# A change to a kernel

A Trainium2 kernel in Tile for eight cores. Each change is traced through the code before it is run; then its result is given, and at the end why.

## The inputs

From the reference program:

~~~python
kernel_name = 'mk_adaln_ffn_d1_seqx_r8_534d3f'
~~~

The reference program's inputs, by name, type and shape, before any split over the cores:

~~~text
x: bfloat16 [128, 32, 512]
cond_512: bfloat16 [128, 64]
L0_cond_weights: bfloat16 [4, 32, 32, 3]
L0_cond_biases: bfloat16 [4, 32]
L0_cond_mod_w: bfloat16 [4, 32, 64]
L0_cond_mod_b: bfloat16 [4, 32]
L0_ffn_gate_w: bfloat16 [16, 512]
L0_ffn_bias: bfloat16 [16]
L0_ffn_Wg: bfloat16 [16, 256, 512]
L0_ffn_Wu: bfloat16 [16, 256, 512]
L0_ffn_Wd: bfloat16 [16, 512, 256]
L0_ffn_Sg: bfloat16 [256, 512]
L0_ffn_Su: bfloat16 [256, 512]
L0_ffn_Sd: bfloat16 [512, 256]
~~~

## The kernel

This version passes the check below.

~~~python
from concourse import mybir
import concourse.bass as bass
A3 = ("core_a", "core_b", "hbm")
BF = mybir.dt.bfloat16
F32 = mybir.dt.float32
FR = mybir.dt.float32r
U32 = mybir.dt.uint32
AF = mybir.ActivationFunctionType
OP = mybir.AluOpType
AX = mybir.AxisListType
NE = 16
PW = [1920, 1536, 1536, 1536]
def input_shard_spec():
    return {
        "x": (A3, None, None),
        "cond_512": (A3, None),
        "L0_ffn_Wg": (("core_a", "core_b"), "hbm", None),
        "L0_ffn_Wu": (("core_a", "core_b"), "hbm", None),
        "L0_ffn_Wd": (("core_a", "core_b"), "hbm", None),
        "L0_ffn_Sg": ("hbm", ("core_a", "core_b")),
        "L0_ffn_Su": ("hbm", ("core_a", "core_b")),
        "L0_ffn_Sd": (A3, None),
    }
def kernel(tc, ins, outs):
    nc = tc.nc
    PS = bass.MemoryType.PSUM
    S = 1.0 / float((32 * 9) ** 0.5)
    groups = [list(range(8))]
    with tc.tile_pool(name="w", bufs=1) as wp, \
         tc.tile_pool(name="psA", bufs=4, space=PS) as psA:
        every = [wp.tile([128, 8, w], BF, name=f"every{i}") for i, w in enumerate(PW)]
        ident = wp.tile([128, 128], F32, name="ident")
        identb = wp.tile([128, 128], BF, name="identb")
        xb = wp.tile([128, 4, 512], BF, name="xb")
        hTb = wp.tile([128, 4, 512], BF, name="hTb")
        cwT = wp.tile([16, 512], BF, name="cwT")
        sel = wp.tile([16, 16, 128], BF, name="sel")
        ext = wp.tile([1, 16], mybir.dt.int32, name="ext")
        ms = tc.manual_schedule(engines={mybir.EngineType.PE, mybir.EngineType.DVE, mybir.EngineType.Activation, mybir.EngineType.Pool})
        ms.__enter__()
        nc.vector.memset(ident[:], 1.0)
        nc.gpsimd.affine_select(out=ident[:], in_=ident[:], pattern=[[-1, 128]], base=0,
                                channel_multiplier=1, compare_op=OP.is_equal, fill=0.0)
        nc.vector.tensor_copy(identb[:], ident[:])
        pe = nc.tensor
        def tok(ap, n):
            return ap.shape_from_register(pe.shape_register(2 * n - 2)) if n else ap
        def wide(ap, n):
            return ap.shape_from_register(pe.shape_register(2 * n - 1)) if n else ap
        def wd(n, a):
            if n == 0:
                return every[0][:, :, 1792 + a * 64:1856 + a * 64]
            i, j = divmod(n - 1, 4)
            return every[i][:, 2 * j:2 * j + 2, 1024 + a * 256:1280 + a * 256]
        def wgu(n, m, a, kt):
            if n == 0:
                return every[0][:, kt * 2 + a, 1536 + m * 128:1664 + m * 128]
            i, j = divmod(n - 1, 4)
            lo = m * 512 + kt * 128
            return every[i][:, 2 * j + a, lo:lo + 128]
        ring = []
        rk = [0]
        def nxt():
            rk[0] += 1
            return ring[rk[0] % 4]
        def gate_up(n, pool):
            res = []
            for a in range(2):
                pgu = []
                for m in range(2):
                    p = nxt()
                    for kt in range(4):
                        nc.tensor.matmul(tok(p[:], n), wgu(n, m, a, kt), tok(hTb[:, kt, :], n), start=(kt == 0), stop=(kt == 3))
                    pgu.append(p)
                sg = pool.tile([128, 512], BF, name=f"sg{n == 0}", bufs=3 if n else 2)
                nc.scalar.activation(sg[:], pgu[0][:], AF.Silu)
                res.append((sg, pgu[1]))
            return res
        def gate_mult(n, pool, cwb, res):
            z = []
            for a, (sg, pu) in enumerate(res):
                zt = pool.tile([128, 512], BF, name=f"z{a}{n == 0}", bufs=7 if n else 1)
                if n > 0:
                    z0 = pool.tile([128, 512], BF, name=f"y{a}", bufs=2)
                    nc.vector.tensor_tensor(out=z0[:], in0=pu[:], in1=sg[:], op=OP.mult)
                    eng = nc.gpsimd if a else nc.vector
                    eng.tensor_tensor(out=zt[:], in0=z0[:], in1=cwb[:], op=OP.mult)
                else:
                    nc.vector.tensor_tensor(out=zt[:], in0=pu[:], in1=sg[:], op=OP.mult)
                z.append(zt)
            return z
        with tc.tile_pool(name="c", bufs=1) as cp, \
             tc.tile_pool(name="psB", bufs=2, space=PS) as psB, \
             tc.tile_pool(name="psC", bufs=2, space=PS) as psC:
            pk = [0]
            def ps(dt=F32, shape=(128, 512)):
                pk[0] += 1
                if pk[0] % 3 == 0:
                    return psB.tile(list(shape), dt, name="pb", tag="b")
                return psA.tile(list(shape), dt, name="pa", tag="a")
            mwn = cp.tile([128, 64], BF, name="mwn")
            condn = cp.tile([16, 64], BF, name="condn")
            mbn = cp.tile([8, 4, 32], BF, name="mbn")
            wn = cp.tile([128, 4, 96], BF, name="wn")
            gwn = cp.tile([16, 512], BF, name="gwn")
            gbb = cp.tile([128, 16], BF, name="gbb")
            rawS = cp.tile([128, 2, 128], BF, name="rawS")
            rawSd = cp.tile([64, 256], BF, name="rawSd")
            raw = [cp.tile([128, 2, 512], BF, name=f"raw{e}", tag=f"raw{e}") for e in range(4)]
            rawd = [cp.tile([128, 2, 256], BF, name=f"rawd{e}") for e in range(4)]
            def wload(e, q):
                for m, nm in enumerate("gu"):
                    q.dma_start(out=raw[e][:, m, :], in_=ins["L0_ffn_W" + nm][e, :, :])
                q.dma_start(out=rawd[e][:], in_=ins["L0_ffn_Wd"][e, :, :].rearrange("(q p) i -> p q i", q=2))
            xv = ins["x"][:, :, :].rearrange("(g b) c l -> (b c) g l", g=4)
            for q in range(4):
                (nc.sync, nc.scalar)[q % 2].dma_start(out=wn[32 * q:32 * q + 32, :, :],
                                                      in_=ins["L0_cond_weights"][:, :, :, :].rearrange("l o c k -> o l (c k)"))
            nc.gpsimd.dma_start(out=mwn[:], in_=ins["L0_cond_mod_w"][:, :, :].rearrange("l c k -> (l c) k"))
            nc.gpsimd.dma_start(out=condn[:], in_=ins["cond_512"][:, :])
            nc.gpsimd.dma_start(out=mbn[0:4, :, :], in_=ins["L0_cond_mod_b"][:, :].unsqueeze(1).to_broadcast([4, 4, 32]))
            nc.gpsimd.dma_start(out=mbn[4:8, :, :], in_=ins["L0_cond_biases"][:, :].unsqueeze(1).to_broadcast([4, 4, 32]))
            wload(0, nc.sync)
            nc.gpsimd.dma_start(out=rawS[:, 0, :], in_=ins["L0_ffn_Sg"][:, :])
            nc.gpsimd.dma_start(out=rawS[:, 1, :], in_=ins["L0_ffn_Su"][:, :])
            nc.gpsimd.dma_start(out=rawSd[:], in_=ins["L0_ffn_Sd"][:, :])
            for h in range(2):
                nc.sync.dma_start(out=xb[:, 2 * h:2 * h + 2], in_=xv[:, 2 * h:2 * h + 2])
            for e in range(1, 4):
                wload(e, nc.sync)
            nc.sync.dma_start(out=gwn[:], in_=ins["L0_ffn_gate_w"][:, :])
            nc.sync.dma_start(out=gbb[:], in_=ins["L0_ffn_bias"][:].unsqueeze(0).to_broadcast([128, 16]))
            warm = cp.tile([1, 1], F32, name="warm")
            nc.vector.memset(warm[:], 1.0)
            nc.scalar.sqrt(warm[:], warm[:])
            mine = [cp.tile([128, w], BF, name=f"mine{i}") for i, w in enumerate(PW)]
            def transposes(i):
                def one(blocks, lo, n, k):
                    pt = ps(BF, [128, 8, 128])
                    for j, src in enumerate(blocks):
                        nc.tensor.transpose(pt[:, j, :n], src, identb[0:n, 0:n])
                    dst = mine[i][:, lo:lo + len(blocks) * n].rearrange("p (j n) -> p j n", n=n)
                    if k:
                        nc.scalar.copy(dst, pt[:, :len(blocks), :n])
                    else:
                        nc.vector.tensor_copy(dst, pt[:, :len(blocks), :n])
                one([raw[i][:, m, k * 128:k * 128 + 128] for m in range(2) for k in range(4)], 0, 128, 1)
                one([rawd[i][:, q, a * 128:a * 128 + 128] for a in range(2) for q in range(2)], 1024, 128, 0)
                if i == 0:
                    one([rawS[:, m, :] for m in range(2)], 1536, 128, 0)
                    one([rawSd[:, a * 128:a * 128 + 128] for a in range(2)], 1792, 64, 0)
            hot = cp.tile([128, 512], BF, name="hot")
            nc.gpsimd.memset(hot[:], 0.0)
            def heat(n):
                p = ps()
                for _ in range(n):
                    nc.tensor.matmul(p[:], identb[:], hot[:], start=True, stop=True)
            heat(10)
            mask4 = cp.tile([128, 4], F32, name="mask4")
            nc.vector.tensor_reduce(out=mask4[:], in_=ident[:].rearrange("p (b c) -> p b c", b=4), axis=AX.X, op=OP.add)
            wv = wn[:].rearrange("p l (c k) -> p l k c", k=3)
            wsq = cp.tile([128, 4, 32, 3], F32, name="wsq")
            ssq = cp.tile([128, 4, 32], F32, name="ssq")
            comp = cp.tile([128, 2, 6, 32], F32, name="comp")
            nc.gpsimd.memset(comp[:], 0.0)
            NB = cp.tile([128, 16, 128], F32, name="NB", tag="NB")
            W2 = cp.tile([128, 6, 128], FR, name="W2")
            def spread(dst, src, eng):
                for b in range(4):
                    o = dst[:, :, b * 32:b * 32 + 32]
                    if eng is nc.scalar:
                        nc.scalar.activation(o, src, AF.Copy, scale=mask4[:, b:b + 1])
                    else:
                        eng.tensor_scalar(out=o, in0=src, scalar1=mask4[:, b:b + 1], scalar2=None, op0=OP.mult)
            def composite(j, l, f):
                for kk, bl in enumerate((0.125, 0.375, 0.375, 0.125)):
                    sl = comp[:, j, kk:kk + 3, :]
                    nc.vector.scalar_tensor_tensor(out=sl, in0=wv[:, l], scalar=bl * f, in1=sl, op0=OP.mult, op1=OP.add)
            W1 = cp.tile([128, 3, 128], FR, name="W1")
            W3 = cp.tile([128, 3, 128], FR, name="W3")
            W4 = cp.tile([128, 6, 128], FR, name="W4")
            WQ = cp.tile([128, 4, 128], F32, name="WQ")
            def flip(dst, j0, n, eng):
                pw = ps(F32, [128, 4, 128])
                for j in range(n):
                    nc.tensor.transpose(pw[:, j, :], NB[:, j0 + j, :], ident[:])
                if eng is nc.scalar:
                    nc.scalar.copy(dst, pw[:, 0:n, :])
                else:
                    nc.vector.tensor_copy(dst, pw[:, 0:n, :])
            pm = psC.tile([128, 512], F32, name="pm")
            pmb = pm[:].bitcast(BF)
            mwT = cp.tile([64, 4, 4, 32], BF, name="mwT")
            condT = cp.tile([64, 16], BF, name="condT")
            mbT = cp.tile([128, 8], F32, name="mbT")
            nc.tensor.transpose(pmb[0:64, 0:128], mwn[:], identb[:])
            nc.tensor.transpose(pmb[0:64, 128:144], condn[:], identb[0:16, 0:16])
            nc.scalar.copy(mwT[:], pmb[0:64, 0:128].rearrange("k (l c) -> k l c", l=4).unsqueeze(2).to_broadcast([64, 4, 4, 32]))
            nc.vector.tensor_copy(condT[:], pmb[0:64, 128:144])
            spread(NB[:, 0:3], wv[:, 0], nc.vector)
            pst = psC.tile([128, 4, 4, 4], F32, name="pst", tag="pm")
            for l in range(4):
                nc.tensor.matmul(pst[:, l].rearrange("p g b -> p (g b)"), mwT[:, l].rearrange("k r c -> k (r c)"), condT[:], start=True, stop=True)
            nc.tensor.transpose(pmb[:, 256:264], mbn[:].rearrange("p a c -> p (a c)"), identb[0:8, 0:8])
            nc.vector.tensor_copy(mbT[:], pmb[:, 256:264])
            nc.scalar.activation(wsq[:].rearrange("p l c k -> p (l c k)"), wn[:].rearrange("p l f -> p (l f)"), AF.Square)
            stm = cp.tile([128, 4, 4, 4], F32, name="stm")
            st = cp.tile([128, 4, 4], F32, name="st")
            nc.vector.tensor_tensor(out=stm[:].rearrange("p l g b -> p (l g) b"), in0=pst[:].rearrange("p l g b -> p (l g) b"),
                                    in1=mask4[:].unsqueeze(1).to_broadcast([128, 16, 4]), op=OP.mult)
            nc.vector.tensor_reduce(out=st[:], in_=stm[:], axis=AX.X, op=OP.add)
            nc.vector.tensor_tensor(out=st[:], in0=st[:], in1=mbT[:, 0:4].unsqueeze(2).to_broadcast([128, 4, 4]), op=OP.add)
            G = range(4)
            B01 = [cp.tile([128, 2, 514], FR, name=f"B01{g}", tag=f"Ba{g}") for g in G]
            B2 = [cp.tile([128, 2, 514], FR, name=f"B2{g}") for g in G]
            for t in B01 + B2:
                nc.gpsimd.memset(t[:, :, 0:514:513].bitcast(F32), 0.0)
            def scale_in(g):
                if g % 2:
                    nc.scalar.activation(B01[g][:, 0, 1:513], xb[:, g], AF.Identity, scale=st[:, 0, g:g + 1])
                else:
                    nc.vector.tensor_scalar(out=B01[g][:, 0, 1:513], in0=xb[:, g], scalar1=st[:, 0, g:g + 1], scalar2=None, op0=OP.mult)
            st2 = cp.tile([128, 4, 4], F32, name="st2")
            nc.vector.tensor_tensor(out=st2[:], in0=st[:], in1=st[:], op=OP.mult)
            flip(W1[:], 0, 3, nc.scalar)
            heat(6)
            nc.vector.tensor_reduce(out=ssq[:], in_=wsq[:], axis=AX.X, op=OP.add)
            spread(NB[:, 3:7], ssq[:], nc.vector)
            flip(WQ[:], 3, 4, nc.scalar)
            heat(4)
            spread(NB[:, 7:10], wv[:, 2], nc.gpsimd)
            transposes(0)
            pd = psC.tile([128, 4, 4], F32, name="pd", tag="pm")
            for l in range(4):
                nc.tensor.matmul(pd[:, l, :], WQ[:, l, :], st2[:, l, :], start=True, stop=True)
            D = cp.tile([128, 4, 4], F32, name="D")
            nc.vector.tensor_scalar(out=D[:], in0=pd[:], scalar1=1e-8 / (S * S), scalar2=None, op0=OP.add)
            nc.scalar.sqrt(D[:], D[:])
            nc.vector.reciprocal(D[:], D[:])
            scale_in(0)
            scale_in(1)
            sc = cp.tile([128, 3, 4], F32, name="sc")
            bi = cp.tile([128, 3, 4], F32, name="bi")
            ed = cp.tile([128, 4], F32, name="ed")
            def tt(o, a, b, op=OP.mult):
                nc.vector.tensor_tensor(out=o, in0=a, in1=b, op=op)
            tt(sc[:, 0], D[:, 0], D[:, 1])
            tt(sc[:, 1], st[:, 1], st[:, 2])
            tt(sc[:, 2], D[:, 2], st[:, 3])
            nc.vector.tensor_scalar(out=bi[:, 0], in0=D[:, 1], scalar1=mbT[:, 4:5], scalar2=None, op0=OP.mult)
            nc.vector.tensor_scalar(out=bi[:, 1], in0=st[:, 2], scalar1=mbT[:, 5:6], scalar2=2.0, op0=OP.mult, op1=OP.mult)
            nc.vector.tensor_scalar(out=bi[:, 2], in0=st[:, 3], scalar1=mbT[:, 6:7], scalar2=None, op0=OP.mult)
            nc.vector.tensor_scalar(out=ed[:], in0=bi[:, 1], scalar1=-0.125, scalar2=None, op0=OP.mult)
            heat(4)
            composite(0, 1, 2.0)
            spread(W2[:], comp[:, 0], nc.scalar)
            scale_in(2)
            scale_in(3)
            cctx = tc.collective(replica_groups=groups, shared_outs=[e[:] for e in every], sems=4)
            cc = cctx.__enter__()
            def gather(i):
                if i:
                    transposes(i)
                cc.remote_dma_broadcast_einops(every[i][:], mine[i][:], remote_sem=cc.sems[i], repeat="R p f -> S p R f")
            gather(0)
            cnt = [0]
            def evac(out, p, scale, bias):
                cnt[0] += 1
                if cnt[0] % 2:
                    nc.scalar.activation(out, p, AF.Identity, bias=bias, scale=scale)
                else:
                    nc.vector.tensor_scalar(out=out, in0=p, scalar1=scale, scalar2=bias, op0=OP.mult, op1=OP.add)
            def conv(taps):
                p = ps()
                for j, (w, r) in enumerate(taps):
                    nc.tensor.matmul(p[:], w, r, start=(j == 0), stop=(j == len(taps) - 1))
                return p
            for g in G:
                p = conv([(W1[:, k, :], B01[g][:, 0, k:k + 512]) for k in range(3)])
                evac(B01[g][:, 1, 1:513], p[:], sc[:, 0, g:g + 1], bi[:, 0, g:g + 1])
            flip(W3[:], 7, 3, nc.scalar)
            composite(1, 3, 1.0)
            spread(NB[:, 10:16], comp[:, 1], nc.gpsimd)
            gather(1)
            for g in G:
                b1 = B01[g][:, 1]
                for q in range(2):
                    p = conv([(W2[:, q, :], b1[:, 2:514]), (W2[:, 2 + q, :], b1[:, 1:513]), (W2[:, 4 + q, :], b1[:, 0:512])])
                    evac(B2[g][:, q, 1:513], p[:], sc[:, 1, g:g + 1], bi[:, 1, g:g + 1])
                bf = B2[g][:].rearrange("p a c -> p (a c)")[:, 1:1028:1025]
                nc.vector.tensor_scalar(out=bf, in0=bf.bitcast(F32), scalar1=ed[:, g:g + 1], scalar2=None, op0=OP.add)
            flip(W4[:, 0:3], 10, 3, nc.scalar)
            flip(W4[:, 3:6], 13, 3, nc.vector)
            gather(2)
            B3 = [cp.tile([128, 2, 514], FR, name=f"B3{g}", tag=f"Ba{g}") for g in G]
            for t in B3:
                nc.gpsimd.memset(t[:, :, 0:514:513].bitcast(F32), 0.0)
            for g in G:
                b2 = B2[g]
                p = conv([(W3[:, 1, :], b2[:, 0, 1:513]), (W3[:, 0, :], b2[:, 1, 0:512]), (W3[:, 2, :], b2[:, 1, 1:513])])
                evac(B3[g][:, 0, 1:513], p[:], sc[:, 2, g:g + 1], bi[:, 2, g:g + 1])
                p = conv([(W3[:, 0, :], b2[:, 0, 1:513]), (W3[:, 1, :], b2[:, 1, 1:513]), (W3[:, 2, :], b2[:, 0, 2:514])])
                evac(B3[g][:, 1, 1:513], p[:], sc[:, 2, g:g + 1], bi[:, 2, g:g + 1])
            gather(3)
            for i in range(4):
                cc.wait_inc(cc.sems[i], 16, acquire=[every[i][:]])
            cctx.__exit__(None, None, None)
            nc.scalar.activation(warm[:], D[0:1, 0, 0:1], AF.Sigmoid)
            gwT = cp.tile([128, 4, 16], FR, name="gwT")
            pg = psC.tile([128, 512], F32, name="pg", tag="pm")
            pgb = pg[:].bitcast(BF)
            for kt in range(4):
                nc.tensor.transpose(pgb[:, kt * 16:kt * 16 + 16], gwn[:, kt * 128:kt * 128 + 128], identb[0:16, 0:16])
            nc.vector.tensor_copy(gwT[:].rearrange("p a b -> p (a b)"), pgb[:, 0:64])
            nc.vector.tensor_copy(sel[:], ident[0:16, 0:16].unsqueeze(2).to_broadcast([16, 16, 128]))
            sig = cp.tile([128, 4, 16], F32, name="sig")
            score = cp.tile([128, 4, 20], F32, name="score")
            rest = cp.tile([128, 4, 20], F32, name="rest")
            picked = cp.tile([128, 4, 16], F32, name="picked")
            used = cp.tile([128, 4, 16], BF, name="used")
            cw = cp.tile([128, 4, 16], BF, name="cw")
            top = cp.tile([128, 4, 8], F32, name="top")
            nc.gpsimd.memset(score[:, :, 16:20], -1e30)
            ones = cp.tile([128, 1], BF, name="ones")
            nc.gpsimd.memset(ones[:], 1.0)
            hh = cp.tile([128, 4, 512], F32, name="hh", tag="NB")
            pl = psC.tile([128, 4, 16], F32, name="pl", tag="pm")
            def last_conv(g):
                p = conv([(W4[:, t, :], B3[g][:, t % 2, t // 2:t // 2 + 512]) for t in range(6)])
                evac(hh[:, g], p[:], D[:, 3, g:g + 1], mbT[:, 7:8])
            def to_tokens(g):
                pT = ps(F32, [128, 4, 128])
                for kt in range(4):
                    nc.tensor.transpose(pT[:, kt, :], hh[:, g, kt * 128:kt * 128 + 128], ident[:])
                hTr = cp.tile([128, 4, 128], FR, name="hTr", tag=f"raw{g}")
                nc.scalar.copy(hTr[:], pT[:])
                nc.vector.tensor_copy(hTb[:, :, g * 128:g * 128 + 128], pT[:])
                return hTr
            def logits(g, hTr):
                for kt in range(4):
                    nc.tensor.matmul(pl[:, g], hTr[:, kt, :], gwT[:, kt, :], start=(kt == 0), stop=(kt == 3))
            last_conv(0)
            last_conv(1)
            last_conv(2)
            hr = [to_tokens(0)]
            last_conv(3)
            hr.append(to_tokens(1))
            hr.append(to_tokens(2))
            logits(0, hr[0])
            logits(1, hr[1])
            hr.append(to_tokens(3))
            logits(2, hr[2])
            logits(3, hr[3])
            nc.scalar.activation(sig[:], pl[:], AF.Sigmoid)
            ring.extend(psA.tile([128, 512], F32, name=f"ring{k}", tag="a") for k in range(4))
            gs = gate_up(0, wp)
            tt(score[:, :, 0:16], sig[:], gbb[:].unsqueeze(1).to_broadcast([128, 4, 16]), OP.add)
            for g in G:
                nc.vector.max(out=top[:, g, :], in_=score[:, g, 0:16])
            nc.vector.memset(top[:, :, 4:8], -1e30)
            den = cp.tile([128, 4], F32, name="den")
            nc.vector.tensor_reduce(out=den[:], in_=top[:, :, 0:4], axis=AX.X, op=OP.add)
            for g in G:
                nc.vector.match_replace(out=rest[:, g], in_to_replace=top[:, g, :], in_values=score[:, g], imm_value=0.0)
            nc.vector.tensor_scalar(out=den[:], in0=den[:], scalar1=1e-20, scalar2=None, op0=OP.add)
            nc.vector.reciprocal(den[:], den[:])
            tt(picked[:], score[:, :, 0:16], rest[:, :, 0:16], OP.subtract)
            tt(cw[:], picked[:], den[:].unsqueeze(2).to_broadcast([128, 4, 16]))
            nc.vector.tensor_scalar(out=used[:], in0=picked[:], scalar1=0.0, scalar2=None, op0=OP.not_equal)
            pcw = psC.tile([128, 1024], BF, name="pcw", tag="pm")
            for g in G:
                nc.tensor.transpose(pcw[0:16, g * 128:g * 128 + 128], cw[:, g, :], identb[:])
            pn = psC.tile([128, 16], F32, name="pn", tag="pm")
            for g in G:
                nc.tensor.matmul(pn[0:1, :], ones[:], used[:, g], start=(g == 0), stop=(g == 3))
            nc.vector.tensor_copy(cwT[:], pcw[0:16, 0:512])
            nact = cp.tile([1, 16], F32, name="nact")
            nc.vector.tensor_scalar(out=nact[:], in0=pn[0:1, :], scalar1=1.0, scalar2=255.0, op0=OP.min, op1=OP.mult)
            nc.vector.tensor_scalar(out=ext[:], in0=nact[:], scalar1=1.0, scalar2=None, op0=OP.add)
            z_s = gate_mult(0, wp, None, gs)
        ms.__exit__(None, None, None)
        with tc.tile_pool(name="e", bufs=2) as ep, \
             tc.tile_pool(name="acc", bufs=1, space=PS) as accp:
            every_o = ep.tile([128, 4, 8, 512], BF, name="every_o", bufs=1)
            acc = [accp.tile([128, 512], F32, name=f"acc{g}") for g in range(4)]
            NU = 17
            LAST = 11
            def extents(n):
                e = (n - 1) // 4 + (n - 1) % 4 * 4
                v = pe.value_load(ext[0:1, e:e + 1], min_val=1, max_val=256)
                pe.move_shape([pe.shape_register(2 * n - 2)], [[(1, v), (256, 2)]])
                pe.move_shape([pe.shape_register(2 * n - 1)], [[(1, v), (PW[(n - 1) // 4], 2)]])
            def down(n, z, gs, aa=(0, 1)):
                for g in gs:
                    for a in aa:
                        nc.tensor.matmul(tok(acc[g][:], n), z[a][:, g * 128:g * 128 + 128], wide(wd(n, a), n),
                                         start=(n == 0 and a == 0), stop=(n == 0 and a == 1))
            zs = {}
            zs[0] = z_s
            ms = tc.manual_schedule(engines={mybir.EngineType.PE})
            ms.__enter__()
            for n in range(1, NU):
                if n > 0:
                    extents(n)
                    pc = nxt()
                    nc.tensor.matmul(pc[:], sel[:, (n - 1) // 4 + (n - 1) % 4 * 4, :], cwT[:], start=True, stop=True)
                    cwb = ep.tile([128, 512], BF, name="cwb")
                    nc.scalar.copy(cwb[:], pc[:])
                zs[n] = gate_mult(n, ep, cwb, gate_up(n, ep))
                if n == 1:
                    down(0, zs[0], range(4), (0,))
                elif 1 < n <= LAST:
                    down(n - 1, zs.pop(n - 1), range(4))
            mo = [ep.tile([128, 512], BF, name=f"mo{g}", bufs=1) for g in range(4)]
            for g in range(4):
                for n in sorted(zs)[1:]:
                    down(n, zs[n], [g])
                down(0, zs[0], [g], (1,))
                nc.vector.tensor_tensor(out=mo[g][:], in0=acc[g][:], in1=xb[:, g], op=OP.add)
            ms.__exit__(None, None, None)
            ov = outs[0][:, :, :].rearrange("(r g b) c l -> g (b c) r l", r=8, g=4)
            with tc.collective(replica_groups=groups, shared_outs=[every_o[:]], sems=4) as cc:
                for g in range(4):
                    cc.remote_dma_broadcast_einops(every_o[:, g], mo[g][:], remote_sem=cc.sems[g], repeat="R p f -> S p R f")
                for g in range(4):
                    cc.wait_inc(cc.sems[g], 16, acquire=[every_o[:, g]])
            for g in range(4):
                (nc.sync, nc.scalar)[g % 2].dma_start(out=ov[g], in_=every_o[:, g])
~~~

## The check

Each version is built for the chip and then run in the instruction-level simulator with its race detector on. The run must end, and the outputs must be finite and agree with the reference within bounds. A version can fail by a data race, a semaphore race, a deadlock, NaN or inf, wrong values, a read of memory that it has not written, or a refusal by the build. The simulator fills memory that was never written with NaN and refuses most reads of bytes that still belong to an earlier tile. Tile gives a tile its slot at its first write; tiles of one tag take their slots in the order in which the code first writes them, while other ready work may be reordered; a deadlock over slots is found when the kernel is built.

## Change 1, to the kernel above

~~~diff
--- before.py
+++ after.py
@@ -1,5 +1,6 @@
 from concourse import mybir
 import concourse.bass as bass
+from concourse.libnrt import PhysicalAddress, get_dma_mask_from_physical, logical_to_physical_core_id
 A3 = ("core_a", "core_b", "hbm")
 BF = mybir.dt.bfloat16
 F32 = mybir.dt.float32
@@ -63,7 +64,7 @@
         def nxt():
             rk[0] += 1
             return ring[rk[0] % 4]
-        def gate_up(n, pool):
+        def gate_up(n, pool, between=None):
             res = []
             for a in range(2):
                 pgu = []
@@ -75,6 +76,8 @@
                 sg = pool.tile([128, 512], BF, name=f"sg{n == 0}", bufs=3 if n else 2)
                 nc.scalar.activation(sg[:], pgu[0][:], AF.Silu)
                 res.append((sg, pgu[1]))
+                if between and a == 0:
+                    between()
             return res
         def gate_mult(n, pool, cwb, res):
             z = []
@@ -89,6 +92,8 @@
                     nc.vector.tensor_tensor(out=zt[:], in0=pu[:], in1=sg[:], op=OP.mult)
                 z.append(zt)
             return z
+        nc.vector.memset(hTb[:, 0], 0.0)
+        hot = hTb[:, 0]
         with tc.tile_pool(name="c", bufs=1) as cp, \
              tc.tile_pool(name="psB", bufs=2, space=PS) as psB, \
              tc.tile_pool(name="psC", bufs=2, space=PS) as psC:
@@ -149,13 +154,11 @@
                 if i == 0:
                     one([rawS[:, m, :] for m in range(2)], 1536, 128, 0)
                     one([rawSd[:, a * 128:a * 128 + 128] for a in range(2)], 1792, 64, 0)
-            hot = cp.tile([128, 512], BF, name="hot")
-            nc.gpsimd.memset(hot[:], 0.0)
             def heat(n):
                 p = ps()
                 for _ in range(n):
-                    nc.tensor.matmul(p[:], identb[:], hot[:], start=True, stop=True)
-            heat(10)
+                    nc.tensor.matmul(p[:], identb[:], hot, start=True, stop=True)
+            heat(8)
             mask4 = cp.tile([128, 4], F32, name="mask4")
             nc.vector.tensor_reduce(out=mask4[:], in_=ident[:].rearrange("p (b c) -> p b c", b=4), axis=AX.X, op=OP.add)
             wv = wn[:].rearrange("p l (c k) -> p l k c", k=3)
@@ -282,6 +285,7 @@
             composite(1, 3, 1.0)
             spread(NB[:, 10:16], comp[:, 1], nc.gpsimd)
             gather(1)
+            nc.scalar.activation(warm[:], D[0:1, 0, 0:1], AF.Sigmoid)
             for g in G:
                 b1 = B01[g][:, 1]
                 for q in range(2):
@@ -305,14 +309,13 @@
             for i in range(4):
                 cc.wait_inc(cc.sems[i], 16, acquire=[every[i][:]])
             cctx.__exit__(None, None, None)
-            nc.scalar.activation(warm[:], D[0:1, 0, 0:1], AF.Sigmoid)
             gwT = cp.tile([128, 4, 16], FR, name="gwT")
             pg = psC.tile([128, 512], F32, name="pg", tag="pm")
             pgb = pg[:].bitcast(BF)
             for kt in range(4):
                 nc.tensor.transpose(pgb[:, kt * 16:kt * 16 + 16], gwn[:, kt * 128:kt * 128 + 128], identb[0:16, 0:16])
             nc.vector.tensor_copy(gwT[:].rearrange("p a b -> p (a b)"), pgb[:, 0:64])
-            nc.vector.tensor_copy(sel[:], ident[0:16, 0:16].unsqueeze(2).to_broadcast([16, 16, 128]))
+            nc.gpsimd.tensor_copy(sel[:], ident[0:16, 0:16].unsqueeze(2).to_broadcast([16, 16, 128]))
             sig = cp.tile([128, 4, 16], F32, name="sig")
             score = cp.tile([128, 4, 20], F32, name="score")
             rest = cp.tile([128, 4, 20], F32, name="rest")
@@ -353,30 +356,31 @@
             logits(3, hr[3])
             nc.scalar.activation(sig[:], pl[:], AF.Sigmoid)
             ring.extend(psA.tile([128, 512], F32, name=f"ring{k}", tag="a") for k in range(4))
-            gs = gate_up(0, wp)
-            tt(score[:, :, 0:16], sig[:], gbb[:].unsqueeze(1).to_broadcast([128, 4, 16]), OP.add)
-            for g in G:
-                nc.vector.max(out=top[:, g, :], in_=score[:, g, 0:16])
-            nc.vector.memset(top[:, :, 4:8], -1e30)
-            den = cp.tile([128, 4], F32, name="den")
-            nc.vector.tensor_reduce(out=den[:], in_=top[:, :, 0:4], axis=AX.X, op=OP.add)
-            for g in G:
-                nc.vector.match_replace(out=rest[:, g], in_to_replace=top[:, g, :], in_values=score[:, g], imm_value=0.0)
-            nc.vector.tensor_scalar(out=den[:], in0=den[:], scalar1=1e-20, scalar2=None, op0=OP.add)
-            nc.vector.reciprocal(den[:], den[:])
-            tt(picked[:], score[:, :, 0:16], rest[:, :, 0:16], OP.subtract)
-            tt(cw[:], picked[:], den[:].unsqueeze(2).to_broadcast([128, 4, 16]))
-            nc.vector.tensor_scalar(out=used[:], in0=picked[:], scalar1=0.0, scalar2=None, op0=OP.not_equal)
-            pcw = psC.tile([128, 1024], BF, name="pcw", tag="pm")
-            for g in G:
-                nc.tensor.transpose(pcw[0:16, g * 128:g * 128 + 128], cw[:, g, :], identb[:])
-            pn = psC.tile([128, 16], F32, name="pn", tag="pm")
-            for g in G:
-                nc.tensor.matmul(pn[0:1, :], ones[:], used[:, g], start=(g == 0), stop=(g == 3))
-            nc.vector.tensor_copy(cwT[:], pcw[0:16, 0:512])
-            nact = cp.tile([1, 16], F32, name="nact")
-            nc.vector.tensor_scalar(out=nact[:], in0=pn[0:1, :], scalar1=1.0, scalar2=255.0, op0=OP.min, op1=OP.mult)
-            nc.vector.tensor_scalar(out=ext[:], in0=nact[:], scalar1=1.0, scalar2=None, op0=OP.add)
+            def combine_weights():
+                tt(score[:, :, 0:16], sig[:], gbb[:].unsqueeze(1).to_broadcast([128, 4, 16]), OP.add)
+                for g in G:
+                    nc.vector.max(out=top[:, g, :], in_=score[:, g, 0:16])
+                nc.vector.memset(top[:, :, 4:8], -1e30)
+                den = cp.tile([128, 4], F32, name="den")
+                nc.vector.tensor_reduce(out=den[:], in_=top[:, :, 0:4], axis=AX.X, op=OP.add)
+                for g in G:
+                    nc.vector.match_replace(out=rest[:, g], in_to_replace=top[:, g, :], in_values=score[:, g], imm_value=0.0)
+                nc.vector.tensor_scalar(out=den[:], in0=den[:], scalar1=1e-20, scalar2=None, op0=OP.add)
+                nc.vector.reciprocal(den[:], den[:])
+                tt(picked[:], score[:, :, 0:16], rest[:, :, 0:16], OP.subtract)
+                tt(cw[:], picked[:], den[:].unsqueeze(2).to_broadcast([128, 4, 16]))
+                nc.vector.tensor_scalar(out=used[:], in0=picked[:], scalar1=0.0, scalar2=None, op0=OP.not_equal)
+                pcw = psC.tile([128, 1024], BF, name="pcw", tag="pm")
+                for g in G:
+                    nc.tensor.transpose(pcw[0:16, g * 128:g * 128 + 128], cw[:, g, :], identb[:])
+                pn = psC.tile([128, 16], F32, name="pn", tag="pm")
+                for g in G:
+                    nc.tensor.matmul(pn[0:1, :], ones[:], used[:, g], start=(g == 0), stop=(g == 3))
+                nc.vector.tensor_copy(cwT[:], pcw[0:16, 0:512])
+                nact = cp.tile([1, 16], F32, name="nact")
+                nc.vector.tensor_scalar(out=nact[:], in0=pn[0:1, :], scalar1=1.0, scalar2=255.0, op0=OP.min, op1=OP.mult)
+                nc.vector.tensor_scalar(out=ext[:], in0=nact[:], scalar1=1.0, scalar2=None, op0=OP.add)
+            gs = gate_up(0, wp, combine_weights)
             z_s = gate_mult(0, wp, None, gs)
         ms.__exit__(None, None, None)
         with tc.tile_pool(name="e", bufs=2) as ep, \
@@ -419,10 +423,24 @@
                 nc.vector.tensor_tensor(out=mo[g][:], in0=acc[g][:], in1=xb[:, g], op=OP.add)
             ms.__exit__(None, None, None)
             ov = outs[0][:, :, :].rearrange("(r g b) c l -> g (b c) r l", r=8, g=4)
+            def route(arm, r):
+                base = arm.logical - arm.logical % 8
+                dst = logical_to_physical_core_id(base, arm.node_id_4)
+                return PhysicalAddress.from_phys(dst), get_dma_mask_from_physical(
+                    logical_to_physical_core_id(base + r, arm.node_id_4), dst)
             with tc.collective(replica_groups=groups, shared_outs=[every_o[:]], sems=4) as cc:
                 for g in range(4):
-                    cc.remote_dma_broadcast_einops(every_o[:, g], mo[g][:], remote_sem=cc.sems[g], repeat="R p f -> S p R f")
-                for g in range(4):
-                    cc.wait_inc(cc.sems[g], 16, acquire=[every_o[:, g]])
+                    for arm in tc.SwitchCoreId([mybir.EngineType.Pool]):
+                        r = arm.logical % 8
+                        if r:
+                            pa, mask = route(arm, r)
+                            cc.remote_dma(every_o[:, g, r], mo[g][:], remote_sem=cc.sems[g], pid=pa.pnc,
+                                          routing_id=pa.rid, dma_engine_mask=mask)
+                        else:
+                            n = sum(bin(route(arm, q)[1]).count("1") for q in range(1, 8))
+                            if g == 0:
+                                cc.wait_entry_barrier(synchronizes=[every_o[:]])
+                            cc.wait_inc(cc.sems[g], n, acquire=[every_o[:, g]])
             for g in range(4):
-                (nc.sync, nc.scalar)[g % 2].dma_start(out=ov[g], in_=every_o[:, g])
+                nc.scalar.dma_start(out=ov[g][:, 0], in_=mo[g][:])
+                nc.sync.dma_start(out=ov[g][:, 1:8], in_=every_o[:, g, 1:8])
~~~

### Trace

1. The hunks, in order.
 - The import adds physical-address helpers.
 - `gate_up` gains `between`, called after `a == 0`.
 - `hot` becomes `hTb[:, 0]`, cleared on DVE. The `hot` tile in `cp` and its Pool memset go, and `heat(10)` becomes `heat(8)`.
 - The Sigmoid on `warm` moves from after the collective to after `gather(1)`.
 - The `sel` copy moves from DVE to Pool.
 - The routing block becomes `combine_weights`, passed to `gate_up(0, ...)`. It touches tag `pm` and tiles `cwT` and `ext`.
 - The last collective becomes `remote_dma` from cores 1 to 7 to core 0, inside `SwitchCoreId` on Pool, with semaphores `cc.sems[0..3]`.
 - The output stores read `mo[g]` for slot 0 and `every_o[:, g, 1:8]` for the rest.

2. `hot`. Is `hTb[:, 0]` written before `heat(8)` reads it? `nc.vector.memset(hTb[:, 0], 0.0)` precedes it in the code under the same tile name, and covers [128, 512] bf16, exactly what the moving operand `hot` streams. The next writers are the copies in `to_tokens`, `hTb[:, :, g * 128:g * 128 + 128]`, after the last `heat(4)`; the tile dependence orders write after read. The four copies together rewrite all 512 columns of `hTb[:, 0]`, so no zero survives into `gate_up`. The `cp` pool shrinks by 1 KiB per partition.

3. `warm`. Is `D` ready at the new place? `nc.vector.reciprocal(D[:], D[:])` comes well before `gather(1)`, and `D` is not written again. `warm` is a dummy target that no output reads. The later ACT functions are Identity and Copy; the Trainium skill's ScalarE page says the back end puts a load before every activation that needs one, so the moved table load changes time only.

4. `sel` on Pool. Operands are `ident`, fp32 in SBUF, and `sel`, bf16 in SBUF, so no PSUM is involved and the cast is an ordinary copy. Source partitions 0 to 15 belong to the same core's share as the destination. The readers are the PE matmuls with `sel[:, ...]` in the expert loop, ordered by the tile dependence. Its Pool neighbours are the collective's waits before it and the `score` memset after it; neither needs `sel`.

5. `combine_weights`, ring order. Run `gate_up(0)`: at `a = 0`, `nxt()` gives `ring[1]` and `ring[2]`; ACT issues `sg` from `ring[1]`; then `between()` runs; at `a = 1` come `ring[3]` and `ring[0]`. The four ring tiles are distinct under `psA` with 4 buffers, and their first-write order is the same as before: 1, 2, 3, 0.

6. Can PE stall for ever on the transposes of `cw` placed between the two halves? The DVE chain starts from `sig`, which ACT makes from `pl` before `gate_up`, and from `gbb`, a DMA. Nothing in it waits on the `a = 1` matmuls or on `gate_mult`. `rest`, `top` and `picked` are written before they are read, in unchanged order. So PE waits on DVE, DVE waits on ACT, and ACT has nothing pending from the `a = 1` half.

7. Tag `pm`, 2 slots: order `pm`, `pst`, `pd`, `pg`, `pl`, `pcw`, `pn`. `pcw` needs `pg` free, whose last reader is the `gwT` copy, already done; `pn` needs `pl` free, whose last reader is `sig`. No later PE work stands before either release. `ext`, `cwT`, `den` and `nact` keep their writers; `ext` is first read by `value_load` in the second schedule.

8. The gather: semaphore count. The old wait was 16 with 8 senders, so each sender's share at one receiver was 2. The new wait computes `n` as the sum of mask bits over q = 1 to 7, and each sender r uses the mask from the same `route(arm, r)`. The Trainium skill's DMA page says each participating engine posts a +1. Two bits per mask would give 14; whatever the bit count, sender and receiver use one function with the same `base`, `r` and destination. For g = 0 to 3 the semaphore differs, so no two groups feed one wait.

9. Can a sender reach core 0 before `every_o` is free there? Core 0 has no send of its own and so calls `cc.wait_entry_barrier(synchronizes=[every_o[:]])` once, at g = 0. How `remote_dma` orders itself against that barrier is not in the printed lines. Core 0's Pool stream then waits on sems 0, 1, 2, 3 in turn, and no other core waits on core 0 after entry, so no cycle forms.

10. The stores. On core 0, slot 0 comes from its own `mo[g]`, which is rank 0's result, and slots 1 to 7 are written by senders 1 to 7 at `every_o[:, g, r]`. The `acquire` covers `every_o[:, g]` before the sync-queue read. The two destinations in `ov[g]` are disjoint, so the scalar and sync stores do not overlap.

11. On cores 1 to 7, who writes `every_o[:, g, 1:8]`? The only destination is `base`, so nobody does. Those cores store their own `mo` into slot 0 and unwritten local bytes into slots 1 to 7. Does this count? If each core's output is compared or every such read refused, it fails by G or E. The printed lines do not say whose output is taken. The scheme (destination fixed at rank 0, slot 0 from the local `mo`, no wait elsewhere) gives a full result at rank 0 only. `every_o` is claimed as a shared output on each core, so its slot is owned by that name.

12. Weighing. Everything up to the second collective closes. The riskiest new access is the read of `every_o[:, g, 1:8]`: on core 0 `cc.wait_inc(cc.sems[g], n, acquire=[every_o[:, g]])` closes it; on the other cores nothing fills it, which is harmless only if the result is read from rank 0. The forecast is a pass, with an unwritten read on cores 1 to 7 as the main alternative.

Verdict before the run: it passes the check (chance of passing: 62 in 100).

### Result

The version read memory that it had not written, or went out of bounds.

~~~text
concourse.bass_interp.WorkerFailure: Worker process crashed during simulation: 4 (exit code 1)
Worker 4 raised RuntimeError: Attempt to read data for sbuf tensor every_o_697 (id: 90) accessed memory that's potentially conflicting with
- wn_129 (line 109, id: 20)
- gwn_130 (line 110, id: 21)
- gbb_131 (line 111, id: 22)
- rawS_132 (line 112, 
~~~

## Why change 1 failed

Another version passed the same check. Against the failing version:

~~~diff
--- before.py
+++ after.py
@@ -430,7 +430,7 @@
                     logical_to_physical_core_id(base + r, arm.node_id_4), dst)
             with tc.collective(replica_groups=groups, shared_outs=[every_o[:]], sems=4) as cc:
                 for g in range(4):
-                    for arm in tc.SwitchCoreId([mybir.EngineType.Pool]):
+                    for arm in tc.SwitchCoreId([mybir.EngineType.Pool, mybir.EngineType.SP]):
                         r = arm.logical % 8
                         if r:
                             pa, mask = route(arm, r)
@@ -441,6 +441,5 @@
                             if g == 0:
                                 cc.wait_entry_barrier(synchronizes=[every_o[:]])
                             cc.wait_inc(cc.sems[g], n, acquire=[every_o[:, g]])
-            for g in range(4):
-                nc.scalar.dma_start(out=ov[g][:, 0], in_=mo[g][:])
-                nc.sync.dma_start(out=ov[g][:, 1:8], in_=every_o[:, g, 1:8])
+                            nc.sync.dma_start(out=ov[g][:, 0], in_=mo[g][:])
+                            nc.sync.dma_start(out=ov[g][:, 1:8], in_=every_o[:, g, 1:8])
~~~

The read that fails is on worker 4, of `every_o`. Only the core with `arm.logical % 8 == 0` receives anything: every sender's destination in `route` is `base`. The stores after the collective stood outside the arms, so all eight cores executed `nc.sync.dma_start(out=ov[g][:, 1:8], in_=every_o[:, g, 1:8])`. On that worker's core no instruction, local or remote, had written those bytes under that name. Pool `e` reuses the space of the closed pool `cp`, so they still belong to `wn`, `gwn`, `gbb`, `rawS` and others, the tiles the message lists. The rule comes from the check's text: most reads of bytes that still belong to an earlier tile are refused. In the earlier kernel every core received all eight slots and waited 16 first, so the same read was filled.

The repair moves both stores into the arm of core 0, next to its `cc.wait_inc`, and adds `mybir.EngineType.SP` to the switch because SP now issues inside it. The unfilled reads disappear, so this cures them.

On a chip (not run) cores 1 to 7 would copy stale SBUF bytes into their own output. No hang follows from the printed lines; the output of those cores is wrong, while core 0's is complete. The passing version leaves their output unstored, so the check evidently does not need it.

The trace in hindsight. Step 11 found the place: cores 1 to 7 "store their own `mo` into slot 0 and unwritten local bytes into slots 1 to 7". It then asked whose output is compared, which does not matter: the check fails "a read of memory that it has not written" on any core, before any comparison. Its last sentence, that the slot "is owned by that name", took allocation for a write. `cp` closing before `every_o` is allocated, and `base` as sole destination, showed the failure beforehand. Step 12 therefore ranked a certain fault as an alternative.

Step 9 is also wrong that core 0's Pool stream "waits on sems 0, 1, 2, 3 in turn": `cc.wait_inc` as called only declares a count and holds no engine; the later read of the buffer in `acquire=` waits. Step 4 puts the collective's waits before `sel` on Pool, with the same error. Step 10 holds for core 0 only, as it says. Step 3's "The later ACT functions are Identity and Copy" leaves out the Sigmoid on `sig` and the Silu in `gate_up`; its conclusion stands.

To carry over. When an all-to-all broadcast becomes a send to one core, check every later read of the receive buffer on the cores that no longer receive: a read left outside the core switch touches unwritten bytes there, whichever core's output is compared.
